# A change to a kernel

A Trainium2 kernel in raw Bass. Each change is traced through the code before it is run; then its result is given, and at the end why.

## The inputs

From the reference program:

~~~python
kernel_name = 'mk_metaformer_d1_conv_nhwc1024_r4_0f139f'
~~~

The reference program's inputs, by name, type and shape:

~~~text
x: float32 [8, 16, 16, 256]
L0_conv_Wq: float32 [256, 256]
L0_conv_bq: float32 [256]
L0_conv_Wk: float32 [256, 256]
L0_conv_bk: float32 [256]
L0_conv_Wv: float32 [256, 256]
L0_conv_bv: float32 [256]
L0_conv_Wo: float32 [256, 256]
L0_conv_bo: float32 [256]
L0_conv_sigma: float32 [1]
L0_ffn_wg: float32 [256, 8]
L0_ffn_w1: float32 [8, 256, 1024]
L0_ffn_w2: float32 [8, 1024, 256]
~~~

## The kernel

This version passes the check below. Parts that the changes do not touch are left out, as marked.

~~~python
import numpy as np
from contextlib import ExitStack
import concourse.bass as bass
from concourse import mybir
B, HH, WW, D = 8, 16, 16, 256
TB = HH * WW
N = B * TB
P = 128
DC = D // P
NT = N // P
E, F = 8, 1024
CAP = N // E
# ... lines 13 to 15 left out
COL_LOGIT, COL_MEAN, COL_TOK = D, D + E, D + E + 1
VW = D + EXTRA
# ... lines 18 to 22 left out
EARLY = B - 2
W1_TURNS = (3, 4, 5, 6)
OFF = 1e30
def shape_constants():
# ... lines 27 to 33 left out
    upper = k[:, None] <= k[None, :]
    rank = np.tile(E - np.arange(E), (P, 2))
    off_row, off_col = np.where(same_row, 0, OFF), np.where(same_col, 0, OFF)
    table = np.concatenate([upper, dist_row, off_row, *dist_col, off_col, rank], 1).astype(np.float32)
# ... lines 38 to 43 left out
TABLE_W = 3 * P + 3 * TB + 2 * E
def wait_apart(eng, sem, value, passed):
    wait(eng, sem, value)
    eng.sem_inc(passed, 1)
def wait(eng, sem, value):
    if isinstance(value, int) and value <= 0:
        return
    eng.wait_ge(sem, value)
class Chain:
    def __init__(self, eng, sem):
        self.eng, self.sem, self.n = eng, sem, 0
    def mark(self, instruction):
        instruction.then_inc(self.sem, 1)
        self.n += 1
    def done(self, instruction=None):
        if instruction is not None:
            self.mark(instruction)
        self.eng.wait_ge(self.sem, self.n)
def build(nc, x, Wq, bq, Wk, bk, Wv, bv, Wo, bo, sigma, wg, w1, w2, tables_in, eye, tokens, slots, out):
# ... lines 63 to 65 left out
    with ctx:
        def sb(name, shape, dt=f32):
            return ctx.enter_context(nc.sbuf_tensor(name, shape, dt))
        def bank(name):
            return ctx.enter_context(nc.psum_tensor(name, [P, 512], f32))
        def sem(name):
            return ctx.enter_context(nc.semaphore(name))
        table_in = sb("table_in", [P, TABLE_W], mybir.dt.uint16)
        table = table_in[:, :].bitcast(bf16)
        upper, dist_row, off_row = (table[:, n * P:(n + 1) * P] for n in range(3))
        dist_col, off_col = table[:, 3 * P:3 * P + 2 * TB], table[:, 3 * P + 2 * TB:3 * P + 3 * TB]
        rank = table[:, 3 * P + 3 * TB:TABLE_W].rearrange("p (a b) -> p a b", a=2)
# ... lines 78 to 80 left out
        ones = sb("ones", [P, P], bf16)
        w1_in_sb, w2_in_sb = sb("w1_in_sb", [P, DC, F]), sb("w2_in_sb", [P, FC, D])
# ... lines 83 to 86 left out
        bo_sb = sb("bo_sb", [P, D])
# ... lines 88 to 91 left out
        a_high, a_low = (sb(f"a_{n}", [P, DC, D], f32r) for n in ("high", "low"))
# ... lines 93 to 97 left out
        obias = sb("obias", [P, D])
        scrap = sb("scrap", [P, 1])
        minus_half = sb("minus_half", [P, NT])
        sl_sb = sb("sl", [P, NT * VW])
        sl = sl_sb[:, :].rearrange("p (t r) -> p t r", t=NT)
        x_sb = sl_sb[:, 0:NT * D].rearrange("p (t d) -> p t d", t=NT)
# ... lines 104 to 106 left out
        xn = sb("xn", [P, 2, D])
# ... lines 108 to 110 left out
        w2_raw = [w2_in_sb[:, :, :], vx[:, 0:FC * D].rearrange("p (c d) -> p c d", c=FC)]
        xT_high, xT_low = ([sb(f"xT_{n}{j}", [P, DC, TB], f32r) for j in range(2)] for n in ("high", "low"))
        qT_high, qT_low = (sb(f"qT_{n}", [P, DC, TB], f32r) for n in ("high", "low"))
        s_row, s_col = sb("s_row", [P, 2, P]), sb("s_col", [P, 2, TB])
        ntop = sb("ntop", [P, 2, 2])
        e_row, e_col = sb("e_row", [P, 2, P]), sb("e_col", [P, 2, TB])
        esum, einv = ([sb(f"{n}{j}", [P, 4]) for j in range(2)] for n in ("esum", "einv"))
        ratio = sb("ratio", [P, 2])
        pT = sb("pT", [P, 2, TB])
        row = [sb(f"row{j}", [P, 2, VW]) for j in range(2)]
# ... lines 121 to 128 stand in the diff
        slot = [sb(f"slot{j}", [P, 2], i32) for j in range(2)]
        empty = sb("empty", [P, VW])
        ss_g, var_g, rstd_g, gsum, ginv, gate_g = (sb(n, [P, NT]) for n in ("ss_g", "var_g", "rstd_g", "gsum", "ginv", "gate_g"))
        lmax_g, shift_g = [sb(f"lmax_g{j}", [P, 2]) for j in range(2)], [sb(f"shift_g{j}", [P, 2, E]) for j in range(2)]
        exp_g = [sb(f"exp_g{j}", [P, 2, E]) for j in range(2)]
        xs = [sb(f"xs{j}", [P, 2, D]) for j in range(2)]
        xg_high, xg_low = ([sb(f"xg_{n}{j}", [P, DC, CAP], f32r) for j in range(2)] for n in ("high", "low"))
        w1_high, w1_low = ([sb(f"w1_{n}{j}", [P, DC, F], f32r) for j in range(2)] for n in ("high", "low"))
        w2_high, w2_low = ([sb(f"w2_{n}{j}", [P, FC, D], f32r) for j in range(2)] for n in ("high", "low"))
# ... lines 138 to 144 stand in the diff
            return ctx.enter_context(nc.psum_tensor(name, [P, 2, 512], f32))
        def halves(a):
            return a.rearrange("p (a b) -> p a b", a=2)
        bank_xT, bank_q, bank_s, bank_pT = (bank(f"bank_{n}") for n in ("xT", "q", "s", "pT"))
# ... lines 149 to 155 stand in the diff
        ps_wgsum, ps_qbias, ps_obias, ps_ow = bank_pT[:, 0:E], bank_pT[:, E:E + DC], ps_o[:, 1, 0:D], ps_o[:, 1, D:VW]
        ps_wo_wgc = ps_o[:, 0, 0:DC * EXTRA].rearrange("p (a b) -> p a b", a=DC)
        ps_h = [ps_xT, ps_q, ps_s, halves(ps_v[:, 0, :])]
        ps_y = [halves(ps_v[:, 1, :]), ps_pT]
        ps_gT = [halves(ps_o[:, j, :]) for j in range(2)]
        ps_y_last = [ps_gT[0][:, 0, :], ps_y[1][:, 1, :]]
# ... lines 162 to 174 left out
        ones_ready, placed, first_onehot_ready, cast_ready = (sem(n) for n in (
            "ones_ready", "placed", "first_onehot_ready", "cast_ready"))
# ... lines 177 to 188 left out
        s_made, top_ready = sem("s_made"), sem("top_ready")
        v_made, v_ready, pre_ready = sem("v_made"), sem("v_ready"), sem("pre_ready")
        e_ready, u_ready = sem("e_ready"), sem("u_ready")
        pT_made, pT_ready = sem("pT_made"), sem("pT_ready")
        o_made, x2_ready = sem("o_made"), sem("x2_ready")
        before_ready = sem("before_ready")
# ... lines 195 to 200 stand in the diff
        attn_step, route_step, gate_step, pre_step = sem("attn_step"), sem("route_step"), sem("gate_step"), sem("pre_step")
        xs_ready, gT_made, gT_ready = sem("xs_ready"), sem("gT_made"), sem("gT_ready")
        xg_split, h_made, h_high_ready, h_split = sem("xg_split"), sem("h_made"), sem("h_high_ready"), sem("h_split")
        y_made, y_ready = sem("y_made"), [sem(f"y_ready{j}") for j in range(2)]
        goal_ready = sem("goal_ready")
        pool_passed, dve_passed = sem("pool_passed"), sem("dve_passed")
# ... lines 207 to 224 left out
        def row_of(i):
            return row_last if i == B - 1 else row[i % 2]
# ... lines 227 to 235 left out
        def _(sp):
# ... lines 237 to 257 left out
            for e in range(E):
                sp.dma_start(slots_view[:, e, :, :], empty[:, None, :].to_broadcast([P, 2, VW])).then_inc(slots_empty, 16)
# ... lines 260 to 264 left out
            sp.dma_start(place_row, tokens[:, NT:NT + CAP]).then_inc(place_in, 16)
            def store_x2(i):
                j, k = i % 2, i // 2
                sp.wait_ge(x2_ready, 2 * i + 2)
                sp.dma_start(out_view[:, tiles(i), :], row[j][:, :, 0:D]).then_inc(x2_stored[j], 16)
# ... lines 270 to 273 left out
            for i in range(EARLY - 1):
                store_x2(i)
            sp.wait_ge(x2_ready, 2 * EARLY)
            sp.dma_start(out_view[:, tiles(EARLY - 1), :], row[1][:, :, 0:D]).then_inc(x2_stored[1], 16)
            sp.wait_ge(w1_split, 2)
            sp.dma_start(w1_in_sb[:, :, :], w1_view[2]).then_inc(w1_in, 16)
            for j in range(2):
                sp.wait_ge(row_sent[j], 32 * (EARLY // 2))
            sp.dma_start(sl_early, slots_view[:, 0, :, :]).then_inc(early_in, 16)
            sp.wait_ge(early_in, 16)
            sp.wait_ge(x2_ready, 2 * (B - 1))
            sp.dma_start(out_view[:, tiles(B - 2), :], row[0][:, :, 0:D]).then_inc(x2_stored[0], 16)
            sp.wait_ge(x2_ready, 2 * B)
            sp.dma_start(w2_raw[1], w2_view[1]).then_inc(w2_in[1], 16)
            sp.wait_ge(row_sent[0], 32 * (B // 2))
            sp.wait_ge(row_sent_last, 32)
# ... lines 290 to 296 stand in the diff
            sp.sem_inc(y_free, 2)
            for e in range(2, E):
                sp.wait_ge(w2_split, e - 1)
                if e == 2:
                    sp.wait_ge(first_w2_low, 1)
                sp.dma_start(w2_raw[e % 2], w2_view[e]).then_inc(w2_in[e % 2], 16)
# ... lines 303 to 310 left out
        def _(pool):
# ... lines 312 to 314 left out
            nc.gpsimd.dma_start(sigma_sb[:, :], sigma[None, :].to_broadcast([P, 1])).then_inc(rows_in, 16)
            nc.gpsimd.dma_start(bo_sb[:, :], bo[None, :].to_broadcast([P, D])).then_inc(rows_in, 16)
            def first_rstd(g):
# ... lines 318 to 321 left out
                nc.gpsimd.tensor_tensor(nmr[:, a:b], minus_mean[:, a:b], rstd[:, a:b], ALU.mult).then_inc(nmr_ready, 1)
                nc.gpsimd.tensor_tensor(std[:, a:b], var_eps[:, a:b], rstd[:, a:b], ALU.mult).then_inc(std_ready, 1)
# ... lines 324 to 327 left out
            bv_cols_wide, bo_cols_wide = (b[:, :].unsqueeze(2).to_broadcast([P, DC, P]) for b in (bv_sb, bo_cols))
            nc.gpsimd.tensor_tensor(bv_wide[:, :, :], bv_cols_wide, bv_cols_wide, ALU.add)
            nc.gpsimd.tensor_tensor(bo_wide[:, :, :], bo_cols_wide, ones_wide[:, :].unsqueeze(1).to_broadcast([P, DC, P]),
                                    ALU.mult).then_inc(wide_ready, 1)
# ... lines 332 to 334 left out
            nc.gpsimd.tensor_tensor(w1_low[0][:, :, :], w1_in_sb[:, :, :], w1_high[0][:, :, :].bitcast(f32), ALU.subtract).then_inc(w1_split, 1)
            first_rstd(4)
            pre = Chain(pool, pre_step)
            def pre_residual(i):
                j = i % 2
                own = xb[j][:, :, COL_LOGIT:COL_LOGIT + E]
                pool.wait_ge(v_ready, i + 1 + (i == B - 1))
                pool.wait_ge(std_ready, x_group(i) + 1)
                wait(pool, x2_ready, 2 * (i - 1))
                pre.mark(nc.gpsimd.tensor_tensor(own, v_sb[j][:, :, VW:MW], std[:, tiles(i)].unsqueeze(2).to_broadcast([P, 2, E]), ALU.mult))
                nc.gpsimd.tensor_tensor(xb[j][:, :, COL_MEAN], minus_mean[:, tiles(i)], ow[:, E:E + 1].to_broadcast([P, 2]), ALU.add)
                nc.gpsimd.tensor_copy(xb[j][:, :, COL_TOK], token[:, tiles(i)])
                pre.done()
                nc.gpsimd.tensor_tensor(own, own, ow[:, None, 0:E].to_broadcast([P, 2, E]), ALU.add).then_inc(pre_ready, 1)
            def x_and_bias(i):
                pool.wait_ge(xT_high_ready, min(i + 2, B))
                wait(pool, x2_ready, 2 * (i - 1))
                nc.gpsimd.tensor_tensor(xb[i % 2][:, :, 0:D], x_sb[:, tiles(i), :],
                                        obias[:, None, :].to_broadcast([P, 2, D]), ALU.add).then_inc(xb_ready, 1)
# ... lines 354 to 358 left out
                        slot_rows, bass.IndirectOffsetOnAxis(ap=slot_of(i)[:, t:t + 1].bitcast(u32), axis=0),
                        row_of(i)[:, t, :], None, bounds_check=E * N - 1, oob_is_err=False).then_inc(
                            row_sent_last if i == B - 1 else row_sent[i % 2], 16)
            def second_w1_low(n):
                c, part = w1_piece(n)
                pool.wait_ge(w1_high_ready, DC + n + 1)
                step = nc.gpsimd.tensor_tensor(w1_low[1][:, c, part], w1_in_sb[:, c, part], w1_high[1][:, c, part].bitcast(f32), ALU.subtract)
                if n == 3:
                    step.then_inc(w1_split, 1)
            pool.wait_ge(b_ready, 1)
            x_and_bias(0)
            pool.wait_ge(token_in, 16)
            pre_residual(0)
            x_and_bias(1)
            first_rstd(5)
            pool.wait_ge(slots_empty, 16 * E)
            for i in range(2, B):
                pre_residual(i - 1)
                x_and_bias(i)
                if i in W1_TURNS:
                    second_w1_low(i - W1_TURNS[0])
                scatter_rows(i - 2)
            pre_residual(B - 1)
# ... lines 382 to 388 stand in the diff
            scatter_rows(B - 2)
            scatter_rows(B - 1)
            def split_w2(e, parts):
                for part in parts:
                    pool.wait_ge(w2_high_ready, 2 * e + part + 1)
                    half = slice(part * FC // 2, (part + 1) * FC // 2)
                    step = nc.gpsimd.tensor_tensor(w2_low[e % 2][:, half, :], w2_raw[e % 2][:, half, :], w2_high[e % 2][:, half, :].bitcast(f32), ALU.subtract)
                if part == 1 or e == 0:
                    step.then_inc(w2_split, 1)
            def slot_rstd(e, turn):
                own = tiles(e)
                pool.wait_ge(ss_g_ready, turn)
                nc.gpsimd.tensor_scalar(var_g[:, own], ss_g[:, own], 1.0 / D, EPS_T, ALU.mult, ALU.add).then_inc(var_g_ready, 1)
# ... lines 402 to 426 left out
                    slot_rstd(e + 3, e + 4)
                scatter_y(e)
            scatter_y(E - 1)
        @block.tensor
        def _(pe):
            def product(out_ap, lhs, rhs, columns, rows):
# ... lines 433 to 445 stand in the diff
                    before_last()
                for c in range(n):
                    (a_h, a_l), (b_h, b_l) = stationary[c], moving[c]
                    third = (a_l, b_h) if last == "stationary" else (a_h, b_l)
                    step = nc.tensor.matmul(out_ap, *third, start=False, stop=c == n - 1)
                return step
            chunk = [slice(d * P, (d + 1) * P) for d in range(DC)]
            whole = slice(0, None)
            def transpose_x(i):
                pe.wait_ge(xn_ready, i + 1)
                wait(pe, xT_ready, i)
                for t in range(2):
                    for c in range(DC):
                        step = nc.tensor.transpose(ps_xT[:, c, t * P:(t + 1) * P], xn[:, t, c * P:(c + 1) * P], ident)
                step.then_inc(xT_made, 1)
            def query(i):
                j = i % 2
                pe.wait_ge(xT_high_ready, i + 1)
                wait(pe, q_ready, i)
                for d in range(DC):
                    step = three_passes(ps_q[:, d, :], [(a_high[:, c, chunk[d]], a_low[:, c, chunk[d]]) for c in range(DC)],
                                        [(xT_high[j][:, c, :], xT_low[j][:, c, :]) for c in range(DC)],
                                        before_last=(lambda: pe.wait_ge(xT_ready, i + 1)) if d == 0 else None)
                step.then_inc(q_made, 1)
            def scores(i):
                j = i % 2
                pe.wait_ge(q_high_ready, i + 1)
                wait(pe, top_ready, 4 * i)
                for t in range(2):
                    three_passes(scores_of(i, t), [(qT_high[:, c, chunk[t]], qT_low[:, c, chunk[t]]) for c in range(DC)],
                                 [(xT_high[j][:, c, :], xT_low[j][:, c, :]) for c in range(DC)], last="stationary",
                                 before_last=(lambda: pe.wait_ge(q_ready, i + 1)) if t == 0 else None).then_inc(s_made, 1)
            def values(i, which=range(2)):
                j = i % 2
                wait(pe, v_ready, i)
                wait(pe, count_read, i - 1)
                for t in which:
                    step = three_passes(ps_v[:, t, 0:MW], [(xT_high[j][:, c, chunk[t]], xT_low[j][:, c, chunk[t]]) for c in range(DC)],
# ... lines 484 to 486 left out
            def transpose_prob(i, which=range(2)):
                wait(pe, pT_ready, 2 * i)
                for t in which:
                    pe.wait_ge(u_ready, 2 * i + t + 1)
                    for c in range(2):
                        step = nc.tensor.transpose(pT_of(i, t)[:, c, t * P:(t + 1) * P], e_col[:, t, c * P:(c + 1) * P], ident)
                    step.then_inc(pT_made, 1)
            def attention_out(i, t):
                pe.wait_ge(pT_ready, 2 * i + (t + 1 if i == B - 1 else 2))
                pe.wait_ge(v_ready, i + 1 + (i == B - 1))
                wait(pe, x2_ready, 2 * (i - 1) + t + 1)
                if i == 0:
                    pe.wait_ge(b_ready, 1)
# ... lines 500 to 517 stand in the diff
                step.then_inc(wo_wgc_made, 1)
            def fold_values():
                pe.wait_ge(wo_ready, 1)
                pe.wait_ge(wo_wgc_ready, 1)
                pe.wait_ge(wv_in, 16)
                for d in range(DC):
                    step = product(ps_v[:, d, 0:VW], wv_sb, woT, chunk[d], whole)
# ... lines 525 to 538 left out
            for d in range(DC):
                step = product(ps_q[:, d, :], wq_sb, wk_sb, chunk[d], whole)
# ... lines 541 to 553 left out
            for d in range(DC):
                step = product(ps_qbias[:, d:d + 1], wk_sb, bq_sb[:, :].unsqueeze(2), chunk[d], whole)
# ... lines 556 to 566 left out
            for i in range(1, B - 1):
# ... lines 568 to 571 left out
                if i > 1:
                    counts(i - 2)
# ... lines 574 to 577 left out
            scores(B - 1)
            counts(B - 3)
            attention_out(B - 2, 0)
            attention_out(B - 2, 1)
            values(B - 1, [0])
            transpose_prob(B - 1, [0])
# ... lines 584 to 609 stand in the diff
                pe.wait_ge(xs_ready, e)
                for t in range(2):
                    for c in range(DC):
                        step = nc.tensor.transpose(ps_gT[e % 2][:, c, t * P:(t + 1) * P], xs[e % 2][:, t, c * P:(c + 1) * P], ident)
                step.then_inc(gT_made, 1)
# ... lines 615 to 628 stand in the diff
                pe.wait_ge(w2_split, e + 1)
                if e == 0:
                    pe.wait_ge(first_w2_low, 1)
                else:
                    pe.wait_ge(h_split, (FC // 2) * (e + 1))
                for t in range(2):
                    own = slice(t * P, (t + 1) * P)
                    step = three_passes(ps_y_last[t] if last else ps_y[j][:, t, :],
                                        [(h_high[j][:, f, own], h_low[j][:, f, own]) for f in range(FC)],
                                        [(w2_high[j][:, f, :], w2_low[j][:, f, :]) for f in range(FC)],
                                        before_last=(lambda: gather_T(1)) if e == 0 and t == 1 else None,
                                        before_pair=(lambda q: pe.wait_ge(h_split, q + 1)) if e == t == 0 else None)
                    if last or t == 1:
# ... lines 642 to 654 left out
        def _(act):
# ... lines 656 to 658 left out
            def normalised_x(i):
                act.wait_ge(nmr_ready, x_group(i) + 1)
                wait(act, xT_made, i)
                for t in range(2):
                    r = 2 * i + t
                    step = nc.scalar.activation(xn[:, t, :], x_sb[:, r, :], ACT.Identity, scale=rstd[:, r:r + 1], bias=nmr[:, r:r + 1])
# ... lines 665 to 668 left out
            def transposed_x(i):
                act.wait_ge(xT_made, i + 1)
                nc.scalar.activation(xT_high[i % 2][:, :, :], ps_xT, ACT.Copy).then_inc(xT_high_ready, 1)
# ... lines 672 to 676 left out
            def transposed_prob(i):
                wait(act, o_made, 2 * i)
                act.wait_ge(pT_made, 2 * i + 2)
                nc.scalar.activation(pT[:, :, :], ps_pT, ACT.Copy).then_inc(pT_ready, 2)
            def transposed_prob_tile(i, t):
                wait(act, o_made, 2 * i)
                act.wait_ge(pT_made, 2 * i + t + 1)
                own = slice(t * P, (t + 1) * P)
                nc.scalar.activation(pT[:, :, own], pT_of(i, t)[:, :, own], ACT.Copy).then_inc(pT_ready, 1)
            def exponentials(i):
                j = i % 2
                wait(act, pT_made, 2 * i)
                for t in range(2):
                    act.wait_ge(top_ready, 4 * i + 2 * t + 2)
                    nc.scalar.activation(e_col[:, t, :], s_col[:, t, :], ACT.Exp, bias=ntop[:, t, 0:1], scale=-1.0, accum_out=esum[j][:, t:t + 1])
                    nc.scalar.activation(e_row[:, t, :], s_row[:, t, :], ACT.Exp, bias=ntop[:, t, 1:2], scale=-1.0,
                                         accum_out=esum[j][:, 2 + t:3 + t]).then_inc(e_ready, 1)
            def values(i):
                act.wait_ge(v_made, i + 1)
                wait(act, pre_ready, i - 1)
                nc.scalar.activation(v_sb[i % 2][:, :, :], ps_v[:, :, 0:MW], ACT.Copy).then_inc(v_ready, 1)
            def second_w1_high(n):
                c, part = w1_piece(n)
                act.wait_ge(w1_in, 32)
                nc.scalar.activation(w1_high[1][:, c, part], w1_in_sb[:, c, part], ACT.Copy).then_inc(w1_high_ready, 1)
            def split_w(high, loaded, raw, ready, e, which=range(2)):
                act.wait_ge(*loaded)
                parts = raw.shape[1] // 2
                for part in which:
                    half = slice(part * parts, (part + 1) * parts)
                    nc.scalar.activation(high[e % 2][:, half, :], raw[:, half, :], ACT.Copy).then_inc(ready, 1)
# ... lines 708 to 712 left out
            nc.scalar.activation(a_high[:, :, :], ps_q, ACT.Copy, scale=-1.0).then_inc(a_high_ready, 1)
            transposed_x(0)
            act.wait_ge(fold_wo, 1)
            nc.scalar.activation(woT[:, :, 0:D], ps_s, ACT.Copy).then_inc(wo_ready, 1)
            normalised_x(1)
            act.wait_ge(wgc_ready, 1)
            nc.scalar.activation(m_high[:, :, VW:MW], wgc[:, :, 0:E], ACT.Copy).then_inc(gate_m_high_ready, 1)
# ... lines 720 to 724 left out
            nc.scalar.activation(m_high[:, :, 0:VW], ps_v[:, :, 0:VW], ACT.Copy).then_inc(m_high_ready, 1)
# ... lines 726 to 741 left out
            def last_values(t):
                act.wait_ge(v_made, B + t)
                wait(act, pre_ready, B - 2)
                nc.scalar.activation(v_sb[(B - 1) % 2][:, t, :], ps_v[:, t, 0:MW], ACT.Copy).then_inc(v_ready, 1)
# ... lines 746 to 750 left out
                transposed_prob_tile(B - 1, t)
            def centred(rows, target, t):
                return nc.scalar.activation(target[:, t, :], rows[:, t, 0:D], ACT.Identity, bias=rows[:, t, COL_MEAN:COL_MEAN + 1])
            act.wait_ge(xT_made, B)
            for t in range(2):
                act.wait_ge(x2_ready, 2 * (B - 2) + t + 1)
# ... lines 757 to 772 stand in the diff
                for t in range(2):
                    r = 2 * e + t
                    step = nc.scalar.activation(square_g[turn % 2][t], sl[:, r, 0:D], ACT.Square, bias=sl[:, r, COL_MEAN:COL_MEAN + 1], accum_out=ss_g[:, r:r + 1])
                step.then_inc(ss_g_ready, 1)
            def slot_exps(e, turn):
                act.wait_ge(shift_g_ready, turn)
                act.wait_ge(rstd_g_ready, turn)
                wait(act, gsum_ready, turn - 2)
# ... lines 781 to 784 left out
            def gathered_T(e):
                act.wait_ge(gT_made, e)
                nc.scalar.activation(xg_high[e % 2][:, :, :], ps_gT[e % 2], ACT.Copy).then_inc(gT_ready, 1)
            def hidden(e, part):
                for q in part:
                    act.wait_ge(h_made, (FC // 2) * e + q + 1)
                    nc.scalar.activation(h_high[e % 2][:, 2 * q:2 * q + 2, :], ps_h[q], ACT.Relu).then_inc(h_high_ready, 1)
# ... lines 792 to 817 left out
                    gathered_T(e + 2)
                split_w2(e + 1)
                if e + 3 < E:
                    slot_squares(e + 3, e + 4)
        @block.vector
        def _(dve):
# ... lines 824 to 830 stand in the diff
            def first_norm(g):
                a, b = X_GROUPS[g]
                dve.wait_ge(x_in[g], 16)
                for i in range(a, b):
                    setup.mark(nc.vector.bn_stats(stats[:, i, :], x_sb[:, i, :]))
                setup.done()
                for i in range(a, b):
                    setup.mark(nc.vector.bn_aggr(mean_var[:, i, :], stats[:, i, :]))
                setup.done()
                nc.vector.tensor_scalar(minus_mean[:, a:b], mean_var[:, a:b, 0], -1.0, None, ALU.mult)
                nc.vector.tensor_scalar(var_eps[:, a:b], mean_var[:, a:b, 1], EPS_C, None, ALU.add).then_inc(var_ready, 1)
            def low_part(low, exact, high):
                return nc.vector.tensor_tensor(low, exact, high.bitcast(f32), ALU.subtract)
# ... lines 844 to 846 left out
            def query_low(i):
                dve.wait_ge(q_high_ready, i + 1)
                for d in range(DC):
                    step = nc.vector.scalar_tensor_tensor(qT_low[:, d, :], ps_q[:, d, :], qbias[:, d:d + 1],
                                                          qT_high[:, d, :].bitcast(f32), ALU.add, ALU.subtract)
                step.then_inc(q_ready, 1)
            def masks():
                dve.wait_ge(const_in, 16)
                dve.wait_ge(rows_in, 32)
                setup.mark(nc.vector.tensor_tensor(decay[:, 0:1], sigma_sb[:, :], sigma_sb[:, :], ALU.mult))
                setup.done()
                setup.done(nc.vector.reciprocal(decay[:, 1:2], decay[:, 0:1]))
                setup.done(nc.vector.tensor_scalar(decay[:, 0:1], decay[:, 1:2], 0.5, None, ALU.mult))
                setup.mark(nc.vector.scalar_tensor_tensor(mask_row[:, :], dist_row, decay[:, 0:1], off_row, ALU.mult, ALU.add))
                setup.mark(nc.vector.scalar_tensor_tensor(halves(mask_col[:, :]), halves(dist_col), decay[:, 0:1],
                                                          off_col.unsqueeze(1).to_broadcast([P, 2, TB]), ALU.mult, ALU.add))
# ... lines 863 to 865 left out
            setup.done(nc.vector.scalar_tensor_tensor(wgc[:, :, 0:E], ps_wgsum.unsqueeze(1).to_broadcast([P, DC, E]), -1.0 / D,
                                                      wg_sb[:, :, :], ALU.mult, ALU.add))
            dve.sem_inc(wgc_ready, 1)
            dve.wait_ge(a_high_ready, 1)
            nc.vector.scalar_tensor_tensor(a_low[:, :, :], ps_q, -1.0, a_high[:, :, :].bitcast(f32), ALU.mult, ALU.subtract).then_inc(a_ready, 1)
            x_low(0)
            dve.wait_ge(qbias_made, 1)
            nc.vector.tensor_scalar(qbias[:, :], ps_qbias, -1.0, None, ALU.mult).then_inc(qbias_ready, 1)
            dve.wait_ge(wo_wgc_made, 1)
            nc.vector.tensor_copy(woT[:, :, D:VW], ps_wo_wgc).then_inc(wo_wgc_ready, 1)
# ... lines 876 to 881 left out
            def bias_rows():
                dve.wait_ge(obias_made, 1)
                setup.mark(nc.vector.tensor_copy(ow[:, :], ps_ow))
                nc.vector.tensor_tensor(obias[:, :], ps_obias, bo_sb[:, :], ALU.add).then_inc(b_ready, 1)
            def maxima(i, t):
                wait_apart(dve, s_made, 2 * i + (t + 1 if i == B - 1 else 2), dve_passed)
                nc.vector.tensor_tensor_reduce(
                    out=s_col[:, t, :], in0=scores_of(i, t), in1=mask_col[:, t * TB:(t + 1) * TB], scale=1.0,
                    scalar=3e38, op0=ALU.add, op1=ALU.min, accum_out=ntop[:, t, 0:1]).then_inc(top_ready, 1)
                nc.vector.tensor_tensor_reduce(
                    out=s_row[:, t, :], in0=scores_of(i, t)[:, t * P:(t + 1) * P], in1=mask_row[:, :], scale=1.0,
                    scalar=3e38, op0=ALU.add, op1=ALU.min, accum_out=ntop[:, t, 1:2]).then_inc(top_ready, 1)
            attn = Chain(dve, attn_step)
            def weights(i, t):
                j = i % 2
                dve.wait_ge(e_ready, 2 * i + t + 1)
                attn.done(nc.vector.reciprocal(einv[j][:, t::2], esum[j][:, t::2]))
                attn.done(nc.vector.tensor_tensor(ratio[:, t:t + 1], esum[j][:, t:t + 1], einv[j][:, 2 + t:3 + t], ALU.mult))
                own = e_col[:, t, t * P:(t + 1) * P]
                nc.vector.scalar_tensor_tensor(own, e_row[:, t, :], ratio[:, t:t + 1], own, ALU.mult, ALU.add).then_inc(u_ready, 1)
            def wide(a):
                return a.unsqueeze(2).to_broadcast([P, 2, E])
            def residual(i, t):
# ... lines 905 to 911 left out
                nc.vector.scalar_tensor_tensor(row_of(i)[:, t, :], ps_o[:, t, 0:VW], einv[j][:, t:t + 1], xb[j][:, t, :],
                                               ALU.mult, ALU.add).then_inc(x2_ready, 1)
            route = Chain(dve, route_step)
            def choose(i):
                logits = row_of(i)[:, :, COL_LOGIT:COL_LOGIT + E]
                dve.wait_ge(x2_ready, 2 * i + 2)
                route.done(nc.vector.tensor_reduce(lmax[:, :], logits, axis=AX.X, op=ALU.max))
                for t in range(2):
# ... lines 920 to 935 stand in the diff
            def turn(i):
                x_low(i + 1)
                maxima(i, 0)
                maxima(i, 1)
                if i == 1:
                    first_norm(5)
                else:
                    place(i - 2, slot_of(i - 2)).then_inc(slot_ready, 1)
                weights(i, 0)
                weights(i, 1)
# ... lines 946 to 952 left out
            dve.wait_ge(m_high_ready, 1)
            low_part(m_low[:, :, 0:VW], ps_v[:, :, 0:VW], m_high[:, :, 0:VW]).then_inc(m_ready, 1)
            first_norm(4)
            query_low(1)
            weights(0, 0)
            weights(0, 1)
# ... lines 959 to 982 stand in the diff
                part = slice(n * FC // 4, (n + 1) * FC // 4)
                return nc.vector.tensor_tensor(w2_low[0][:, part, :], w2_in_sb[:, part, :], w2_high[0][:, part, :].bitcast(f32), ALU.subtract)
            def slot_shift(e):
                dve.wait_ge(*slots_landed(e))
                logits = sl[:, tiles(e), COL_LOGIT:COL_LOGIT + E]
                gate.done(nc.vector.tensor_reduce(lmax_g[e % 2][:, :], logits, axis=AX.X, op=ALU.max))
                nc.vector.tensor_tensor(shift_g[e % 2][:, :, :], logits, wide(lmax_g[e % 2][:, :]), ALU.subtract).then_inc(shift_g_ready, 1)
            gate = Chain(dve, gate_step)
            def gathered(e):
                dve.wait_ge(*slots_landed(e))
                for t in range(2):
                    r = 2 * e + t
# ... lines 995 to 1001 stand in the diff
                    dve.wait_ge(w1_high_ready, w1_high_count(e) + c + 1)
                    step = nc.vector.tensor_tensor(w1_low[e % 2][:, c, :], w1_in_sb[:, c, :], w1_high[e % 2][:, c, :].bitcast(f32), ALU.subtract)
                if c == DC - 1:
                    step.then_inc(w1_split, 1)
            def hidden_low(e, part=range(FC // 2)):
                j = e % 2
                for q in part:
                    dve.wait_ge(h_high_ready, (FC // 2) * e + q + 1)
                    nc.vector.scalar_tensor_tensor(h_low[j][:, 2 * q:2 * q + 2, :], ps_h[q], 0.0,
                                                   h_high[j][:, 2 * q:2 * q + 2, :].bitcast(f32), ALU.max, ALU.subtract).then_inc(h_split, 1)
            def output_rows(e, turn):
                j, last = e % 2, e == E - 1
                dve.wait_ge(gsum_ready, turn)
                gate.done(nc.vector.reciprocal(ginv[:, tiles(e)], gsum[:, tiles(e)]))
                gate.done(nc.vector.tensor_tensor(gate_g[:, tiles(e)], ginv[:, tiles(e)], rstd_g[:, tiles(e)], ALU.mult))
                dve.wait_ge(y_free, e + 1)
                nc.vector.tensor_copy(goal[j][:, :], sl[:, tiles(e), COL_TOK]).then_inc(goal_ready, 1)
                for t in range(2):
                    if last or t == 0:
                        dve.wait_ge(y_made, e + 1 + t)
                    r = 2 * e + t
                    step = nc.vector.scalar_tensor_tensor(y[j][:, t, :], ps_y_last[t] if last else ps_y[j][:, t, :], gate_g[:, r:r + 1],
                                                          sl[:, r, 0:D], ALU.mult, ALU.add)
                    if last or t == 1:
# ... lines 1026 to 1032 stand in the diff
            first_w2_piece(3).then_inc(first_w2_low, 1)
            hidden_low(0, [1, 2, 3])
            gathered(1)
            slot_shift(1)
            slot_shift(0)
            split_w1(2, which=[0])
            gathered_low(1)
# ... lines 1040 to 1062 left out
def kernel(**inputs):
# ... lines 1064 to 1073 left out
    out = nc.dram_tensor("out_0", [B, HH, WW, D], mybir.dt.float32, kind="ExternalOutput").ap()
# ... lines 1075 to 1077 left out
~~~

## The check

Each version is built for the chip and then run in the instruction-level simulator with its race detector on. The run must end, and the outputs must be finite and agree with the reference within bounds. A version can fail by a data race, a semaphore race, a deadlock, NaN or inf, wrong values, a read of memory that it has not written, or a refusal by the build. The simulator fills memory that was never written with NaN and refuses most reads of bytes that still belong to an earlier tile.

## Change 1, to the kernel above

~~~diff
--- before.py
+++ after.py
@@ -121,8 +121,8 @@
         row_last, slot_last = sb("row_last", [P, 2, VW]), sb("slot_last", [P, 2], i32)
         lmax, rmax = sb("lmax", [P, 2]), sb("rmax", [P, 2])
         ranked = sb("ranked", [P, 2, E])
-        chosen = sb("chosen", [P, 2, E], bf16)
-        both = sb("both", [P, E], bf16)
+        chosen_wide = [sb(f"chosen{j}", [P, 3, E], bf16) for j in range(2)]
+        chosen = [c[:, 1:3, :] for c in chosen_wide]
         before = [sb(f"before{j}", [P, E], bf16) for j in range(2)]
         counted, loc = sb("counted", [P, 2, E]), sb("loc", [P, 2])
         place_of = [sb(f"place_of{j}", [P, 2]) for j in range(2)]
@@ -138,7 +138,8 @@
         h_high, h_low = ([sb(f"h_{n}{j}", [P, FC, CAP], f32r) for j in range(2)] for n in ("high", "low"))
         y = [sb(f"y{j}", [P, 2, D]) for j in range(2)]
         goal = [sb(f"goal{j}", [P, 2], i32) for j in range(2)]
-        xn2, onehot, sl_early = [xn, s_col], [y[0], e_col], sl[:, 0:2, :]
+        onehot_6, onehot_7, sl_early = y[0], h_high[1][:, 0:2, :], sl[:, 0:2, :]
+        row7_high, row7_low = h_high[0][:, 0:2, :], h_low[0][:, 0:2, :]
         place_row = bv_wide[:, :, :].rearrange("p a b -> p (a b)")
         square_g = [[pT[:, 0, :], pT[:, 1, :]], [b[:, :, :].rearrange("p a b -> p (a b)") for b in (e_row, s_row)]]
         def two_banks(name):
@@ -149,7 +150,6 @@
         ps_xT, ps_q, ps_s, ps_pT = (halves(b[:, :]) for b in (bank_xT, bank_q, bank_s, bank_pT))
         ps_v, ps_o = two_banks("banks_v"), two_banks("banks_o")
         ps_count = halves(ps_v[:, 0, MW:MW + 2 * E])
-        ps_count_late = halves(bank_xT[:, 0:2 * E])
         ps_x0 = [ps_q[:, 0, :], ps_s[:, 0, :]]
         ps_s_last = [ps_s[:, 0, :], ps_xT[:, 1, :]]
         ps_pT_last = [ps_pT, ps_q]
@@ -195,6 +195,7 @@
         chosen_ready, count_made, count_read, slot_ready = (sem(n) for n in ("chosen_ready", "count_made", "count_read", "slot_ready"))
         token_ready = sem("token_ready")
         xn2_ready, onehot_ready, xs0_ready, x0_made = sem("xn2_ready"), sem("onehot_ready"), sem("xs0_ready"), sem("x0_made")
+        row7_high_ready, row7_low_ready, x0_high_ready = sem("row7_high_ready"), sem("row7_low_ready"), sem("x0_high_ready")
         early_in, place_in = sem("early_in"), sem("place_in")
         ss_g_ready, var_g_ready, rstd_g_ready, shift_g_ready, gsum_ready = (sem(n) for n in (
             "ss_g_ready", "var_g_ready", "rstd_g_ready", "shift_g_ready", "gsum_ready"))
@@ -290,7 +291,7 @@
             def load_slots(e, group):
                 sp.dma_start(sl[:, tiles(e), :], slots_view[:, e, :, :]).then_inc(slots_in[group], 16)
             load_slots(1, 0)
-            sp.wait_ge(xs0_ready, 1)
+            sp.wait_ge(xs0_ready, 2)
             load_slots(0, 1)
             for e in range(2, E):
                 load_slots(e, 2)
@@ -382,7 +383,7 @@
             pool.wait_ge(placed, 1)
             pool.wait_ge(place_in, 16)
             for t in range(2):
-                nc.gpsimd.tensor_scalar(onehot[0][:, t, :], place_row, place_of[0][:, t:t + 1], None, ALU.is_equal).then_inc(first_onehot_ready, 1)
+                nc.gpsimd.tensor_scalar(onehot_6[:, t, :], place_row, place_of[0][:, t:t + 1], None, ALU.is_equal).then_inc(first_onehot_ready, 1)
             nc.gpsimd.tensor_copy(slot_of(B - 2)[:, :], place_of[0][:, :]).then_inc(cast_ready, 1)
             pool.wait_ge(cast_ready, 1)
             pool.wait_ge(early_in, 16)
@@ -433,13 +434,15 @@
                 for c in range(DC):
                     step = nc.tensor.matmul(out_ap, lhs[:, c, columns], rhs[:, c, rows], start=c == 0, stop=c == DC - 1)
                 return step
-            def three_passes(out_ap, stationary, moving, last="moving", before_last=None, before_pair=None):
+            def three_passes(out_ap, stationary, moving, last="moving", before_last=None, before_pair=None, before_chunk=None):
                 n = len(stationary)
                 for c in range(n):
                     (a_h, a_l), (b_h, b_l) = stationary[c], moving[c]
                     second = (a_h, b_l) if last == "stationary" else (a_l, b_h)
                     if before_pair and c % 2 == 0:
                         before_pair(c // 2)
+                    if before_chunk:
+                        before_chunk(c)
                     nc.tensor.matmul(out_ap, a_h, b_h, start=c == 0, stop=False)
                     nc.tensor.matmul(out_ap, *second, start=False, stop=False)
                 if before_last:
@@ -500,18 +503,19 @@
                 for c in range(2):
                     step = nc.tensor.matmul(ps_o[:, t, 0:VW], pT[:, c, t * P:(t + 1) * P], v_sb[i % 2][:, c, 0:VW], start=c == 0, stop=c == 1)
                 step.then_inc(o_made, 1)
-            def counts(i, late=False):
+            def counts(i):
                 pe.wait_ge(chosen_ready, i + 1)
-                wait(pe, before_ready, i)
                 wait(pe, count_read, i)
-                if not late:
-                    pe.wait_ge(v_ready, i + 2)
-                ps, b = ps_count_late if late else ps_count, before[i % 2]
-                nc.tensor.matmul(ps[:, 0, :], upper, chosen[:, 0, :], start=True, stop=False)
-                nc.tensor.matmul(ps[:, 0, :], ones[:, :], b[:, :], start=False, stop=True)
-                nc.tensor.matmul(ps[:, 1, :], upper, chosen[:, 1, :], start=True, stop=False)
-                nc.tensor.matmul(ps[:, 1, :], ones[:, :], chosen[:, 0, :], start=False, stop=False)
-                nc.tensor.matmul(ps[:, 1, :], ones[:, :], b[:, :], start=False, stop=True).then_inc(count_made, 1)
+                pe.wait_ge(v_ready, min(i + 2, B + 1))
+                new, old = chosen_wide[i % 2], chosen_wide[1 - i % 2]
+                nc.tensor.matmul(ps_count, ones[:, :], new[:, 0:2, :], start=True, stop=False)
+                if i:
+                    for t in range(2):
+                        nc.tensor.matmul(ps_count, ones[:, :], old[:, 1 + t:2 + t, :].to_broadcast([P, 2, E]), start=False, stop=False)
+                if i > 1:
+                    pe.wait_ge(before_ready, i - 1)
+                    nc.tensor.matmul(ps_count, ones[:, :], before[1 - i % 2][:, :].unsqueeze(1).to_broadcast([P, 2, E]), start=False, stop=False)
+                nc.tensor.matmul(ps_count, upper, new[:, 1:3, :], start=False, stop=True).then_inc(count_made, 1)
             def fold_logits():
                 for d in range(DC):
                     step = product(ps_wo_wgc[:, d, :], wo_sb, wgc, chunk[d], whole)
@@ -584,26 +588,35 @@
             values(B - 1, [1])
             transpose_prob(B - 1, [1])
             attention_out(B - 1, 0)
-            counts(B - 2, late=True)
+            counts(B - 2)
             attention_out(B - 1, 1)
             keep_warm(WARM_TAIL, ps_pT)
-            def dispatch(n, t):
-                pe.wait_ge(xn2_ready, 2 * n + t + 1)
-                pe.wait_ge(onehot_ready if n else first_onehot_ready, t + 1)
+            def dispatch_6(t):
+                pe.wait_ge(xn2_ready, t + 1)
+                pe.wait_ge(first_onehot_ready, t + 1)
                 for c in range(DC):
-                    nc.tensor.matmul(ps_x0[c], xn2[n][:, t, chunk[c]], onehot[n][:, t, :], start=n == t == 0, stop=False)
+                    nc.tensor.matmul(ps_x0[c], xn[:, t, chunk[c]], onehot_6[:, t, :], start=t == 0, stop=False)
+            def dispatch_7(t):
+                pe.wait_ge(row7_high_ready, t + 1)
+                pe.wait_ge(onehot_ready, t + 1)
+                for c in range(DC):
+                    nc.tensor.matmul(ps_x0[c], row7_high[:, t, chunk[c]], onehot_7[:, t, :], start=False, stop=False)
+                pe.wait_ge(row7_low_ready, t + 1)
+                for c in range(DC):
+                    nc.tensor.matmul(ps_x0[c], row7_low[:, t, chunk[c]], onehot_7[:, t, :], start=False, stop=False)
             def dispatch_early():
-                pe.wait_ge(xs0_ready, 1)
-                for c in range(DC):
-                    for t in range(2):
+                for t in range(2):
+                    pe.wait_ge(xs0_ready, t + 1)
+                    for c in range(DC):
                         step = nc.tensor.matmul(ps_x0[c][:, t * P:(t + 1) * P], xs[0][:, t, chunk[c]], ident, start=False, stop=t == 1)
-                    step.then_inc(x0_made, 1)
+                        if t == 1:
+                            step.then_inc(x0_made, 1)
             pe.wait_ge(top_ready, 4 * B)
-            dispatch(0, 0)
-            counts(B - 1, late=True)
-            dispatch(0, 1)
-            dispatch(1, 0)
-            dispatch(1, 1)
+            counts(B - 1)
+            dispatch_6(0)
+            dispatch_6(1)
+            dispatch_7(0)
+            dispatch_7(1)
             dispatch_early()
             pe.wait_ge(count_read, B)
             def gather_T(e):
@@ -615,14 +628,16 @@
             def hidden(e):
                 j = e % 2
                 pe.wait_ge(w1_split, e + 1)
-                pe.wait_ge(gT_ready, e + 1)
+                if e:
+                    pe.wait_ge(gT_ready, e)
                 for q in range(FC // 2):
                     wait(pe, h_split, (FC // 2) * (e - 1) + q + 1)
                     for u in range(2):
                         f = slice((2 * q + u) * P, (2 * q + u + 1) * P)
                         step = three_passes(ps_h[q][:, u, :], [(w1_high[j][:, c, f], w1_low[j][:, c, f]) for c in range(DC)],
                                             [(xg_high[j][:, c, :], xg_low[j][:, c, :]) for c in range(DC)],
-                                            before_last=(lambda: pe.wait_ge(xg_split, e + 1)) if q == u == 0 else None)
+                                            before_last=(lambda: pe.wait_ge(xg_split, e + 1)) if q == u == 0 else None,
+                                            before_chunk=(lambda c: pe.wait_ge(x0_high_ready, c + 1)) if e == q == u == 0 else None)
                     step.then_inc(h_made, 1)
             def expert_out(e):
                 j, last = e % 2, e == E - 1
@@ -757,16 +772,14 @@
                 centred(row[0], xn, t).then_inc(xn2_ready, 1)
             for t in range(2):
                 act.wait_ge(x2_ready, 2 * (B - 1) + t + 1)
-                centred(row_last, s_col, t).then_inc(xn2_ready, 1)
+                centred(row_last, row7_high, t).then_inc(row7_high_ready, 1)
             act.dma_start(out_view[:, tiles(B - 1), :], row_last[:, :, 0:D]).then_inc(x2_stored_last, 16)
             act.wait_ge(early_in, 16)
             for t in range(2):
-                step = centred(sl_early, xs[0], t)
-            step.then_inc(xs0_ready, 1)
+                centred(sl_early, xs[0], t).then_inc(xs0_ready, 1)
             for c in range(DC):
                 act.wait_ge(x0_made, c + 1)
-                step = nc.scalar.activation(xg_high[0][:, c, :], ps_x0[c], ACT.Copy)
-            step.then_inc(gT_ready, 1)
+                nc.scalar.activation(xg_high[0][:, c, :], ps_x0[c], ACT.Copy).then_inc(x0_high_ready, 1)
             def slot_squares(e, turn):
                 act.wait_ge(*slots_landed(e))
                 wait(act, ss_g_ready, turn - 2)
@@ -824,7 +837,8 @@
             setup = Chain(dve, setup_step)
             nc.vector.memset(ones_wide[:, :], 1.0).then_inc(ones_ready, 1)
             nc.vector.memset(minus_half[:, :], -0.5)
-            nc.vector.memset(before[0][:, :], 0.0)
+            for j in range(2):
+                nc.vector.memset(chosen_wide[j][:, 0:1, :], 0.0)
             nc.vector.memset(wgc[:, :, E:E + 1], -1.0 / D)
             nc.vector.memset(wgc[:, :, E + 1:EXTRA], 0.0)
             setup.mark(nc.vector.memset(ones[:, :], 1.0))
@@ -920,16 +934,10 @@
                     route.mark(nc.vector.scalar_tensor_tensor(ranked[:, t, :], logits[:, t, :], lmax[:, t:t + 1], rank[:, t, :], ALU.is_equal, ALU.mult))
                 route.done()
                 route.done(nc.vector.tensor_reduce(rmax[:, :], ranked[:, :, :], axis=AX.X, op=ALU.max))
-                nc.vector.tensor_tensor(chosen[:, :, :], rank, wide(rmax[:, :]), ALU.is_equal).then_inc(chosen_ready, 1)
+                nc.vector.tensor_tensor(chosen[i % 2][:, :, :], rank, wide(rmax[:, :]), ALU.is_equal).then_inc(chosen_ready, 1)
             def place(i, target):
-                j = i % 2
-                dve.wait_ge(chosen_ready, i + 1)
-                route.mark(nc.vector.tensor_tensor(both[:, :], chosen[:, 0, :], chosen[:, 1, :], ALU.add))
                 dve.wait_ge(count_made, i + 1)
-                nc.vector.tensor_tensor(counted[:, :, :], ps_count_late if i >= EARLY else ps_count, chosen[:, :, :], ALU.mult).then_inc(count_read, 1)
-                route.done()
-                if i < B - 1:
-                    nc.vector.tensor_tensor(before[1 - j][:, :], before[j][:, :], both[:, :], ALU.add).then_inc(before_ready, 1)
+                nc.vector.tensor_tensor(counted[:, :, :], ps_count, chosen[i % 2][:, :, :], ALU.mult).then_inc(count_read, 1)
                 dve.wait_ge(count_read, i + 1)
                 route.done(nc.vector.tensor_reduce(loc[:, :], counted[:, :, :], axis=AX.X, op=ALU.add))
                 return nc.vector.scalar_tensor_tensor(target[:, :], loc[:, :], float(E), rmax[:, :], ALU.mult, ALU.subtract)
@@ -959,24 +967,29 @@
             bias_rows()
             for i in range(1, B - 1):
                 turn(i)
+            def row7_remainder(t):
+                dve.wait_ge(row7_high_ready, t + 1)
+                nc.vector.scalar_tensor_tensor(row7_low[:, t, :], row_last[:, t, 0:D], row_last[:, t, COL_MEAN:COL_MEAN + 1],
+                                               row7_high[:, t, :].bitcast(f32), ALU.add, ALU.subtract).then_inc(row7_low_ready, 1)
             maxima(B - 1, 0)
             place(B - 3, slot_of(B - 3)).then_inc(slot_ready, 1)
             maxima(B - 1, 1)
+            weights(B - 1, 0)
             residual(B - 2, 0)
-            weights(B - 1, 0)
+            weights(B - 1, 1)
             residual(B - 2, 1)
-            weights(B - 1, 1)
             choose(B - 2)
             residual(B - 1, 0)
             route.done(place(B - 2, place_of[0]))
             dve.sem_inc(placed, 1)
             residual(B - 1, 1)
             choose(B - 1)
+            row7_remainder(0)
             route.done(place(B - 1, place_of[1]))
             dve.wait_ge(place_in, 16)
-            dve.wait_ge(pT_made, 2 * B)
             for t in range(2):
-                nc.vector.tensor_scalar(onehot[1][:, t, :], place_row, place_of[1][:, t:t + 1], None, ALU.is_equal).then_inc(onehot_ready, 1)
+                nc.vector.tensor_scalar(onehot_7[:, t, :], place_row, place_of[1][:, t:t + 1], None, ALU.is_equal).then_inc(onehot_ready, 1)
+            row7_remainder(1)
             nc.vector.tensor_copy(slot_of(B - 1)[:, :], place_of[1][:, :]).then_inc(slot_ready, 1)
             def first_w2_piece(n):
                 dve.wait_ge(w2_high_ready, 2)
@@ -995,7 +1008,7 @@
                     step = nc.vector.tensor_scalar(xs[e % 2][:, t, :], sl[:, r, 0:D], sl[:, r, COL_MEAN:COL_MEAN + 1], None, ALU.add)
                 step.then_inc(xs_ready, 1)
             def gathered_low(e):
-                dve.wait_ge(gT_ready, e + 1)
+                dve.wait_ge(gT_ready, e)
                 nc.vector.tensor_tensor(xg_low[e % 2][:, :, :], ps_gT[e % 2], xg_high[e % 2][:, :, :].bitcast(f32), ALU.subtract).then_inc(xg_split, 1)
             def split_w1(e, which=range(DC)):
                 for c in which:
@@ -1026,7 +1039,7 @@
                         step.then_inc(y_ready[j], 1)
             first_w2_piece(2)
             for c in range(DC):
-                dve.wait_ge(gT_ready, 1)
+                dve.wait_ge(x0_high_ready, c + 1)
                 step = nc.vector.tensor_tensor(xg_low[0][:, c, :], ps_x0[c], xg_high[0][:, c, :].bitcast(f32), ALU.subtract)
             step.then_inc(xg_split, 1)
             hidden_low(0, [0])
~~~

### Trace

1. The hunks in order:
- Buffers: `chosen` and `both` give way to two `chosen_wide` [P,3,E] bf16 tiles, with `chosen` a view of slots 1:3. `before` stays.
- `onehot_6` is y[0], `onehot_7` is in h_high[1], and row7_high/row7_low are in h_high[0]/h_low[0].
- `ps_count_late` (bank_xT) is dropped, so all counts use `ps_count` in bank 0 of banks_v.
- New semaphores: row7_high_ready, row7_low_ready, x0_high_ready.
- SP waits for xs0_ready 2. Pool writes onehot_6.
- `three_passes` gains before_chunk.
- `counts` is rewritten. The dispatch functions are split in two, with `dispatch_early` waiting per t.
- `hidden` waits gT_ready e, plus x0_high_ready for e=0.
- ACT: row 7 goes to row7_high, and increments come per t and per c.
- DVE: memsets of slot 0 of chosen_wide replace that of before[0]. `choose` and `place` are altered, the tail is reordered, and gathered_low waits e.

2. Arithmetic of `counts(0)`. `ones` times `new[:, 0:2, :]` gives zero for t=0 (slot 0 was memset) and the total of slot 1 for t=1. `upper` times `new[:, 1:3, :]` adds the inclusive prefix. The output is [P,2,E], and start=True is on the first matmul only. The result is a correct prefix for the first pair of tiles.

3. `counts(1)`. `old` is chosen_wide[0]; its slots 1 and 2 are each broadcast over both outputs, which adds all of pair 0. `if i > 1` is false, so no `before` is read. This is also correct.

4. Could `choose` overwrite `old` while PE reads it? choose(B-1) writes buffer 1. Its last reader as `old` is counts(6), because 1-6%2 = 1. The printed tail puts `place(B - 2, place_of[0])` before choose(B-1), and place(6) waits `count_made, 7`, the increment on the last matmul of counts(6). Matmuls complete in order, so this closes. For middle turns the call to choose stands in lines left out.

5. `counts(2)`. `old` is pair 1, so pair 0 has to come from `before[1]`. The code reads `pe.wait_ge(before_ready, i - 1)`, which is before_ready >= 1, then a matmul with `before[1 - i % 2][:, :]`. Who raises before_ready?
- The old increment was in `place`: `nc.vector.tensor_tensor(before[1 - j][:, :], ... both[:, :], ALU.add).then_inc(before_ready, 1)`. The hunk deletes it together with its `if i < B - 1:`.
- The new `place` holds the wait for count_made, the product into `counted`, the wait for count_read, the reduction into `loc` and the return. The header gives 10 new lines, and the hunk's printed new side counts to 10: four in `choose`, six from `def place` on. No line is missing there.
- No other added line names before_ready except the wait. Added lines write neither `before[0]` nor `before[1]`, and the memset of before[0] is also gone.

6. Could an unseen line raise it? Lines left out are unchanged from the passing version. There, counts(i) waited for before_ready at i, and place(0), place(1), ... supplied exactly one increment each, so that place(i-1) brings the value to i. The printed lines thus account for the whole count, and after their removal the semaphore stays at 0.

7. When is it met? On PE, `for i in range(1, B - 1)` issues `counts(i - 2)` for i > 1: counts(0) at i=2, counts(1) at i=3, counts(2) at i=4. At i=4 the wait for value 1 blocks PE's stream after three matmuls of counts(2). The final `upper` matmul never issues, so count_made stays at 2. DVE in turn(4) runs place(2), which waits `count_made, i + 1` = 3 and blocks. x_low and residual of later pairs stop behind it, and ACT, Pool and SP then wait on x2_ready, slot_ready and the like. Nothing can release PE.

8. Would an earlier stage fail first? PSUM: counts(0) waits v_ready >= 2, so ACT has read pair 1's values before `start=True` clears the bank's bits. This is the same condition as the old non-late path. The new operands are bf16 on both sides, and the broadcast has step 0 in a free dimension, leaving partitions to dim 0. The slot-0 memsets precede `setup.mark(nc.vector.memset(ones...))` on DVE, and later chosen_ready increments follow on the same queue. No earlier fault shows.

9. Late counts in banks_v. counts(6) waits v_ready >= min(8, 9) = 8: seven for pairs 0 to 6 and one for `last_values(0)`, so half 0 of pair 7 is already read out. counts(7) waits 9, with both halves read. `pe.wait_ge(count_read, B)` still precedes the expert use of ps_v. This holds.

10. The tail semaphores. gT_ready now starts with gathered_T(1), so waiting e in `hidden` and `gathered_low` fits: e=1 needs 1. x0_high_ready reaches 2, one per chunk; `before_chunk` asks c+1. xs0_ready reaches 2, as SP asks. xn2_ready reaches 2, as dispatch_6 asks.

11. Aliases. row7_high in h_high[0] is read by dispatch_7 before hidden(0) on PE, and ACT writes h_high[0] after h_made. onehot_7 in h_high[1] is overwritten only for expert 1, after later h_made values. `row7_remainder(t)` waits row7_high_ready t+1 before reading. No fault here.

12. Weighing: the unraised before_ready is certain on every schedule and comes mid-loop, ahead of the tail. The unwritten `before` read stands behind that wait and is never reached, so neither NaN nor a refused read is met first. The forecast is that PE stops at counts(2) and the kernel hangs.

Verdict before the run: it deadlocks (chance of passing: 3 in 100).

### Result

The version deadlocked.

~~~text
DeadlockException: Deadlock detected!
simulate(): machine quiescent with 20 timeline(s) still parked — deadlock:
  core 0 I-101: parked on SemWait { wait: SyncWait { sync_type: semaphore, id: 131, ant_name: Some("row_sent0"), wait_mode: sem_ge_imm, wait_value: Some(64), wait_reg: None }, receive_overhead_ns: 0 }
  core 0 I-2219: parked on SemWait { wait: SyncWait { sync_type: semaphore, id: 175, ant_name: Some("v_made"), wait_mode: sem_ge_imm, wait_value: Some(5), wait_reg: None }, receive_overhead_ns: 4 }
  core 0 I-2772: parked on SemWait { wait: SyncWait { sync_type: semaphore, id: 186, ant_name: Some("count_made"), wait_mode: sem_ge_imm, wait_value: Some(3), wait_reg: None }, receive_overhead_ns: 7 }
  core 0 I-285: parked on SemWait { wait: SyncWait { sync_type: semaphore, id: 188, ant_name: Some("slot_ready"), wait_mode: sem_ge_imm, wait_value: Some(3), wait_reg: None }, receive_overhead_ns: 8 }
[cut]
~~~

## Trying a fix

Steps 5 and 7 found this: `count_made` at 3 is DVE's `place(2)`, `v_made` at 5 is ACT's `values(4)`, both behind PE in `counts(2)`. `slot_ready` 3 and `row_sent0` 64 are likely followers on left-out lines; the cut message omits `before_ready`. `place` must supply the running sum.

~~~diff
--- before.py
+++ after.py
@@ -939,4 +939,12 @@
                 dve.wait_ge(count_made, i + 1)
                 nc.vector.tensor_tensor(counted[:, :, :], ps_count, chosen[i % 2][:, :, :], ALU.mult).then_inc(count_read, 1)
+                if i < B - 2:
+                    wait(dve, before_ready, i)
+                    total = before[1 - i % 2][:, :]
+                    step = nc.vector.tensor_tensor(total, chosen[i % 2][:, 0, :], chosen[i % 2][:, 1, :], ALU.add)
+                    if i:
+                        route.done(step)
+                        step = nc.vector.tensor_tensor(total, total, before[i % 2][:, :], ALU.add)
+                    step.then_inc(before_ready, 1)
                 dve.wait_ge(count_read, i + 1)
                 route.done(nc.vector.tensor_reduce(loc[:, :], counted[:, :, :], axis=AX.X, op=ALU.add))
~~~

`place(0)` to `place(5)` raise `before_ready` to 6, the value `counts(7)` asks. `place(i)` leaves pairs 0 to i in `before[1 - i % 2]`, which `counts(i + 2)` reads. `count_made` orders the overwrite behind `counts(i)`, and DVE's own wait orders successive updates and increments. Sums per partition stay at most 12, exact in bf16. No tile is added. The main risk is a fault in the rewritten tail, which the deadlock hid. Chance of passing: 83 in 100.

The patched version passed the check.

The run confirms that the sum and its six increments are supplied, and that the tail behind the hang passes; the patched version was not run on a chip. This cures the fault. It gives up a `place` free of the running sum: up to two additions stand on DVE before `loc`. "`place` must supply the running sum" is too strong: another engine could, given the waits that its own reads and writes need. The try's link of `slot_ready` and `row_sent0` to left-out lines was a guess.

## Why change 1 failed

The deciding rule comes from the code: a `wait_ge` whose count no remaining increment can reach never passes. Before the change, `place(i - 1)` raised `before_ready` to the value i that `counts(i)` asked, with the same instruction that wrote the buffer to be read.

A chip would hang too (not run). The Trainium skill's "Debugging Trainium Hangs" names unsatisfiable semaphore waits as a cause.

The trace in hindsight. The forecast was right, and for the real cause. Step 5 decided it, by finding the deleted increment and counting the hunk's ten new lines; step 7 gave the stopping point, and both hold. Step 6 inferred the content of left-out lines from the passing version's wait values; the result bears it out, since no hidden line raised `before_ready` in time. Steps 9 to 11, on the tail, lie behind the hang and were not exercised by the first run. The patched version keeps those lines and passes with them.

To carry over. When a change deletes lines that raise semaphores, list those semaphores and find, for each remaining wait on them, enough surviving increments to reach its count and, where it guards a buffer, a surviving writer of that buffer.
